# A change to a kernel

A Trainium2 kernel in raw Bass. Each change is traced through the code before it is run; then its result is given, and at the end why.

## The inputs

From the reference program:

~~~python
kernel_name = 'mk_sandwich_d1_jaxref_r8_8aa103'
_drawn_inputs = setup_inputs
def setup_inputs(seed: int=0):
    np.random.seed(seed)
    _w = jnp.asarray
    def _L0_attn_setup():
        import jax, jax.numpy as jnp
        import numpy as np
        B, N, D = (2, 256, 128)
        H, QH, DH = (8, 16, 64)
        SOFTCLAMP = 50.0
        def _rmsnorm(x, w):
            eps = jnp.finfo(x.dtype).eps
            return x * jax.lax.rsqrt(jnp.mean(x * x, axis=-1, keepdims=True) + eps) * w
        def _l2norm(x):
            n = jnp.maximum(jnp.linalg.norm(x, axis=-1, keepdims=True), 1e-12)
            return x / n
        def _mh_rmsnorm(x, gamma):
            scale = (gamma + 1.0) * np.sqrt(x.shape[-1]).astype(np.float32)
            return _l2norm(x) * scale[None, :, None, :]
        key = jax.random.key(seed)
        ks = jax.random.split(key, 7)
        return {'tokens': jax.random.normal(ks[0], (B, N, D), jnp.float32), 'norm_w': jnp.ones((D,), jnp.float32) + 0.02 * jax.random.normal(ks[1], (D,), jnp.float32), 'Wq': 0.02 * jax.random.normal(ks[2], (D, QH * DH), jnp.float32), 'Wkv': 0.02 * jax.random.normal(ks[3], (D, 2 * H * DH), jnp.float32), 'Wout': 0.02 * jax.random.normal(ks[4], (H * DH, D), jnp.float32), 'q_gamma': 0.02 * jax.random.normal(ks[5], (QH, DH), jnp.float32), 'k_gamma': 0.02 * jax.random.normal(ks[6], (H, DH), jnp.float32)}
    _L0_attn_in = _L0_attn_setup()
    def _L0_ffn_setup():
        import jax, jax.numpy as jnp
        import numpy as np
        B, N, D = (4, 256, 128)
        SPARSITY = 0.01
        key = jax.random.key(seed)
        k1, k2, k3 = jax.random.split(key, 3)
        x = jax.random.normal(k1, (B, N, D), dtype=jnp.float32)
        spatial = jax.random.normal(k2, (D, D), dtype=jnp.float32) * 0.02
        freq = jnp.fft.fft(spatial, axis=-1)
        k = int(D * SPARSITY)
        mag = jnp.abs(freq)
        kth = jax.lax.top_k(mag, k)[0][:, -1:]
        w_sparse = jnp.where(mag >= kth, freq, 0.0 + 0j)
        bias = jax.random.normal(k3, (D,), dtype=jnp.float32) * 0.01
        return {'x': x, 'w_freq_real': jnp.real(w_sparse).astype(jnp.float32), 'w_freq_imag': jnp.imag(w_sparse).astype(jnp.float32), 'bias': bias}
    _L0_ffn_in = _L0_ffn_setup()
    _d = {'L0_attn_tokens': _L0_attn_in['tokens'], 'L0_attn_norm_w': _L0_attn_in['norm_w'], 'L0_attn_Wq': _L0_attn_in['Wq'], 'L0_attn_Wkv': _L0_attn_in['Wkv'], 'L0_attn_Wout': _L0_attn_in['Wout'], 'L0_attn_q_gamma': _L0_attn_in['q_gamma'], 'L0_attn_k_gamma': _L0_attn_in['k_gamma'], 'L0_ffn_w_freq_real': _L0_ffn_in['w_freq_real'], 'L0_ffn_w_freq_imag': _L0_ffn_in['w_freq_imag'], 'L0_ffn_bias': _L0_ffn_in['bias']}
    _x0 = _d['L0_attn_tokens']
    _d['L0_attn_tokens'] = jax.random.normal(jax.random.fold_in(jax.random.key(seed), 1), (8, 512, 128), dtype=_x0.dtype)
    del _x0
    return _d
def setup_inputs(seed=0):
    import zlib
    import numpy as np
    out = dict(_drawn_inputs(seed))
    spreads = {}
    factors = {'L0_attn_q_gamma': 4.608, 'L0_attn_k_gamma': 4.689, 'L0_ffn_bias': 4.166}
    for name, (base, spread) in spreads.items():
        noise = np.random.default_rng([zlib.crc32(name.encode()), seed]).standard_normal(out[name].shape)
        drawn = base * np.exp(spread * noise) if base else spread * noise
        out[name] = jnp.asarray(drawn.astype(out[name].dtype))
    for name, factor in factors.items():
        out[name] = (out[name] * factor).astype(out[name].dtype)
    return out
~~~

## The kernel

This version passes the check below. Parts that the changes do not touch are left out, as marked.

~~~python
import concourse.bass as bass
from concourse import mybir
from contextlib import ExitStack
FP32 = mybir.dt.float32
FP16 = mybir.dt.float16
INT32 = mybir.dt.int32
ALU = mybir.AluOpType
ACT = mybir.ActivationFunctionType
AX = mybir.AxisListType
P = 128
B, N, D = 8, 512, 128
KH, G, DH = 8, 2, 64
T = N // P
QW, KW = KH * G * DH, KH * DH
X_SCALE, W_SCALE = 64.0, 1024.0
V_SCALE = X_SCALE
EXP_BIAS = 4.5
QK_SCALE = 256.0
EPS_LN, EPS_RMS = 1e-5, 1.1920928955078125e-07
SOFTCLAMP = 50.0
UNITS = 3
P_AT = [[0, 512], [1024, 1408], [1792, 2176], [2048, 2432]]
P_LEN = 2560
P_DVE = 1536
RN_STEPS = 3 + 3 * 3
PJ, TR = 4, 4
def wait(eng, sem, value):
    if isinstance(value, int) and value <= 0:
        return
    eng.wait_ge(sem, value)
def wait_apart(eng, sem, value, steps):
    wait(eng, sem, value)
    if not isinstance(value, int):
        eng.sem_inc(steps, 1)
def min_batch(n):
    return min(n, B) if isinstance(n, int) else n
def build(nc, x, norm_w, wq, wkv, wout, q_gamma, k_gamma, w_real, w_imag, bias, dft, out):
    x_t = x.rearrange("b (t p) d -> b p t d", p=P)
    out_t = out.rearrange("b (t p) d -> b p t d", p=P)
    ctx = ExitStack()
    with ctx:
        def sb(name, shape, dtype=FP32):
            return ctx.enter_context(nc.sbuf_tensor(name, shape, dtype))
        def sem(name):
            return ctx.enter_context(nc.semaphore(name))
        w_hi = sb("w_hi", [P, QW + 2 * KW], FP16)
        w_lo = sb("w_lo", [P, QW + 2 * KW], FP16)
        w_top = sb("w_top", [P, 1]); w_max = sb("w_max", [1, 1]); w_guard = sb("w_guard", [1, 1])
        w_big = sb("w_big", [P, 1])
        w_unit = sb("w_unit", [P, 1]); w_unit2 = sb("w_unit2", [P, 1])
        norm_floor = sb("norm_floor", [P, 1])
        exp_bias = sb("exp_bias", [P, 1])
        w_out = sb("w_out", [P, 4, D])
        nw_col = sb("nw_col", [P, 1])
        mix = sb("mix", [P, P])
        bias_all = sb("bias_all", [P, P])
        ones_row = sb("ones_row", [1, P])
        ident = sb("ident", [P, P])
        ident16 = sb("ident16", [P, P], FP16)
        ones8 = sb("ones8", [KH, P])
        g8m = sb("g8m", [KH, 1]); g8g = sb("g8g", [KH, 1]); g8r = sb("g8r", [KH, 1])
        m8b = sb("m8b", [KH, KH])
        gain = sb("gain", [P, QW])
        clamp = sb("clamp", [P, KH])
        minus_half = sb("minus_half", [P, T])
# ... lines 66 to 76 left out
        rn = sb("rn", [P, 2, 24])
        qn = sb("qn", [P, QW])
        kn = sb("kn", [P, KW])
        qs = [sb(f"qs{i}", [P, KH * G, 2, DH], FP16) for i in range(2)]
# ... lines 81 to 90 left out
        g8, g8a, g8n = small[3:]
        g8b = qn[0:KH, :].rearrange("p (h d) -> p h d", h=KH)
        tables = raw[1][:, 0:3 * P].rearrange("p (k n) -> p k n", k=3)
        wf = raw[1][:, 3 * P:5 * P].rearrange("p (k n) -> p k n", k=2)
# ... lines 95 to 101 left out
        oT = sb("oT", [P, T, 4, P])
        attn = sb("attn", [P, T, D])
        xres = sb("xres", [P, T, D])
        z2 = sb("z2", [P, T, D])
        x1 = xres
        xn3 = z2
        x3T = sb("x3T", [P, T * P])
        y = attn
        z4 = z2
        res = z2
        ln = [[sb(f"ln{k}_{i}", [P, T, w] if w > 1 else [P, T]) for i, w in enumerate((6, 2, 1, 1))]
              for k in range(3)]
        score = [ctx.enter_context(nc.psum_tensor(f"score{i}", [P, 2, 512], FP32)) for i in range(2)]
        acc = ctx.enter_context(nc.psum_tensor("acc", [P, G, 512], FP32))
        bank = [ctx.enter_context(nc.psum_tensor(f"bank{i}", [P, 512], FP32)) for i in range(2)]
        bank16 = [bk[:].bitcast(FP16) for bk in bank]
        acc_o = acc[:, :, 0:T * (DH + 1)].rearrange("p g (t c) -> p g t c", c=DH + 1)
        s_const = sem("s_const"); s_setup = sem("s_setup"); s_gp = sem("s_gp"); s_pe0 = sem("s_pe0")
        s_w = sem("s_w"); s_tab = sem("s_tab"); s_g = sem("s_g"); s_g8 = sem("s_g8"); s_wabs = sem("s_wabs"); s_wout = sem("s_wout")
        ve_steps = sem("ve_steps"); gp_steps = sem("gp_steps")
        x_loaded = [sem("x_even_loaded"), sem("x_odd_loaded")]; r_loaded = sem("r_loaded"); res_free = sem("res_free")
        st_done = [sem(f"st{k}_done") for k in range(4)]
        mv_done = [sem(f"mv{k}_done") for k in range(4)]
        ve_done = [sem(f"ve{k}_done") for k in range(4)]
        rs_done = [sem(f"rs{k}_done") for k in range(4)]
        xn_done = sem("xn_done"); xt_done = sem("xt_done"); xt_copied = sem("xt_copied")
        pj_done = sem("pj_done"); pj_copied = sem("pj_copied")
        vhi_done = sem("vhi_done"); sq_done = sem("sq_done"); sqk_done = sem("sqk_done"); ssq_done = sem("ssq_done"); rn_chain = sem("rn_chain")
        qn_done = sem("qn_done"); qg_done = sem("qg_done")
        xlo_copied = sem("xlo_copied"); vlo_done = sem("vlo_done")
        phi_done = sem("phi_done"); plo_done = sem("plo_done"); s_wn = sem("s_wn"); s_wp = sem("s_wp")
# ... lines 133 to 137 left out
        ot_done = sem("ot_done"); ot_copied = sem("ot_copied"); op_done = sem("op_done")
        op_copied = sem("op_copied"); z2_done = sem("z2_done"); x1_done = sem("x1_done")
        xn3_done = sem("xn3_done"); ft_done = sem("ft_done"); ft_copied = sem("ft_copied")
        ff_done = sem("ff_done"); y_done = sem("y_done"); z4_done = sem("z4_done")
        res_done = sem("res_done")
        block = ctx.enter_context(nc.Block())
        def batches(eng, iteration):
            iteration(0, 0, True, False, True)
            with eng.Fori(1, B - 3, 2) as b:
                iteration(b, 1, True, True, True)
                iteration(b + 1, 0, True, True, True)
            iteration(B - 3, 1, True, True, True)
            iteration(B - 2, 0, True, True, False)
            iteration(B - 1, 1, False, True, False)
        @block.sync
        def _(sp):
            sp.sem_inc(res_free, 16)
            sp.dma_start(xin[0][:], x_t[0]).then_inc(x_loaded[0], 16)
            sp.dma_start(prob[0][:, 0:QW], wq).then_inc(s_w, 16)
# ... lines 157 to 167 left out
            def load_next(b, par):
                wait(sp, xn_done, T * (b + 1))
                sp.dma_start(xin[par][:], x_t[b + 2]).then_inc(x_loaded[par], 16)
            def load_residual(b):
                wait(sp, res_done, b)
                sp.dma_start(xres[:], x_t[b]).then_inc(r_loaded, 16)
            def store(p):
                wait(sp, res_done, p + 1)
                sp.dma_start(out_t[p], res[:]).then_inc(res_free, 16)
            def iteration(b, par, prep):
                if prep:
                    load_next(b, par)
                load_residual(b)
                if not (isinstance(b, int) and b == 0):
                    store(b - 1)
# ... lines 183 to 189 left out
            store(B - 1)
            sp.wait_ge(res_free, 16 * (B + 1))
        @block.tensor
        def _(pe):
            def setup():
# ... lines 195 to 210 left out
                pe.matmul(bank[1][:, P:2 * P], wr, msin, start=False, stop=True).then_inc(s_pe0, 1)
                pe.wait_ge(s_setup, 4)
                pe.matmul(bank[0][:, 0:P], ones_row[:], bias_row, start=True, stop=True).then_inc(s_pe0, 1)
                pe.wait_ge(s_setup, 6)
                pe.matmul(bank[1][:, 0:P], a_t[:, 0, :], cos, start=True, stop=False)
                pe.matmul(bank[1][:, 0:P], a_t[:, 1, :], msin, start=False, stop=True).then_inc(s_pe0, 1)
            def x_transpose(nb):
                wait(pe, tr_copied, TR * T * nb - 1)
                wait(pe, xn_done, T * (nb + 1))
                for t in range(T):
                    mm = pe.transpose(bank[0][:, t * P:(t + 1) * P], xn[:, t, :], ident[:])
                mm.then_inc(xt_done, 1)
            def project(nb, t, looped, post, half):
# ... lines 224 to 227 left out
                for c in (2 * half, 2 * half + 1):
                    if c >= 2:
                        wait(pe, pj_copied, PJ * n + c - 1)
                    elif t == 0:
                        wait(pe, tr_copied, 16 * nb)
# ... lines 233 to 236 left out
                    else:
                        wait(pe, pj_copied, PJ * n - 1 + c)
                    tile, cols = slice(t * P, (t + 1) * P), slice(c * 512, (c + 1) * 512)
                    pe.matmul(bank[c % 2][:], xT_hi[:, tile], w_hi[:, cols], start=True, stop=False)
# ... lines 241 to 244 left out
            def transposes(nb, t, looped, post, half):
                n, p = T * nb + t, nb - 2
                wait(pe, lo_done, 2 * (n + 1))
                for c in (2 * half, 2 * half + 1):
                    if c >= 2:
                        wait(pe, tr_copied, TR * n + c - 1)
                    elif t == 0:
                        wait(pe, pj_copied, PJ * (n + (2 if looped else 3)) + 3 + c)
                    elif looped and t == 1:
                        wait(pe, pj_copied, PJ * (n + 2) + 3 + c)
                    elif post and t == 2:
                        wait(pe, *((ft_copied, p + 1), (y_done, p + 1))[c])
                    else:
                        wait(pe, tr_copied, TR * n - 1 + c)
                    for k in range(8):
                        h, half = 4 * (c - 2) + k // 2, k % 2
                        src = qs[t % 2][:, 8 * c + k] if c < 2 else ks[t % 2][:, h, half:half + 2]
                        mm = pe.transpose(bank16[c % 2][:, k * P:(k + 1) * P],
                                          src.rearrange("p s d -> p (s d)"), ident16[:])
                    mm.then_inc(tr_done, 1)
            def scores(b, par, h, u):
                q = KH * b + h
                if h == 0 and u == 0:
                    wait(pe, tr_copied, 16 * (b + 1))
                wait(pe, tanh_done, UNITS * q + u - 1)
                s = score[(UNITS * h + u) % 2]
                for j, at in (((0, 0),), ((1, 0),), ((2, 0), (3, 256)))[u]:
                    for half in range(2):
                        for g in range(G):
                            mm = pe.matmul(s[:, g, at:at + N - j * P], kT[par][:, 2 * h + half, j * P:(j + 1) * P],
                                           qT[par][:, G * h + g, j * P:N], start=(half == 0), stop=(half == 1))
                mm.then_inc(s_done, 1)
# ... lines 277 to 295 left out
            def o_transposes(p, prep, half):
                if half == 0:
                    wait(pe, o_done, KH * (p + 1))
                for t in (2 * half, 2 * half + 1):
                    if half == 1:
                        wait(pe, ot_copied, T * p + t - 1)
                    elif prep:
                        wait(pe, pj_copied, PJ * (T * (p + 2) + 1) + 3 + t)
                    for c in range(4):
                        mm = pe.transpose(bank[t % 2][:, c * P:(c + 1) * P],
                                          otok[:, t, c * P:(c + 1) * P], ident[:])
                    mm.then_inc(ot_done, 1)
            def out_project(p):
                if isinstance(p, int) and p == 0:
                    pe.wait_ge(s_wout, 1)
                wait(pe, ot_copied, T * (p + 1))
                for t in range(T):
                    for c in range(4):
                        mm = pe.matmul(bank[0][:, t * P:(t + 1) * P], oT[:, t, c, :], w_out[:, c, :],
                                       start=(c == 0), stop=(c == 3))
                mm.then_inc(op_done, 1)
            def f_transpose(p, prep):
                wait(pe, xn3_done, T * (p + 1))
                if prep:
                    wait(pe, tr_copied, TR * (T * (p + 2) + 1) + 3)
                for t in range(T):
                    mm = pe.transpose(bank[0][:, t * P:(t + 1) * P], xn3[:, t, :], ident[:])
                mm.then_inc(ft_done, 1)
            def f_mix(p, prep):
                wait(pe, ft_copied, p + 1)
                if prep:
                    wait(pe, tr_copied, TR * (T * (p + 2) + 1) + 4)
                for t in range(T):
                    mm = pe.matmul(bank[1][:, t * P:(t + 1) * P], x3T[:, t * P:(t + 1) * P], mix[:],
                                   start=True, stop=True)
                mm.then_inc(ff_done, 1)
# ... lines 332 to 355 left out
            def iteration(b, par, prep, post, ahead):
                for h in range(KH):
                    for u in range(UNITS):
                        scores(b, par, h, u)
                        extra(b, h, u, prep, post, ahead)
                    for g in range(G):
                        if h >= 1:
                            values(b, par, h - 1, g)
                        elif post:
                            values(b - 1, 1 - par, KH - 1, g)
                        if g == 0:
                            extra(b, h, 3, prep, post, ahead)
            setup()
            pe.wait_ge(s_setup, 8)
            x_transpose(0)
            for t in range(T):
# ... lines 372 to 386 left out
        def _(act):
            def x_copy(nb):
                wait(act, xt_done, nb + 1)
                wait(act, pj_done, 16 * nb)
                act.activation(xT_hi[:], bank[0][:], ACT.Copy, scale=X_SCALE).then_inc(xt_copied, 1)
            def p_copy(nb, npar, t, half):
                n = T * nb + t
                for c in (2 * half, 2 * half + 1):
                    wait(act, pj_done, PJ * n + c + 1)
                    if c == 0:
                        wait(act, qn_done, 2 * (n - 1))
                    if c == 2:
                        wait(act, ssq_done, 2 * (n - 1))
                        act.activation(sqk[t % 2][:], bank[0][:], ACT.Square).then_inc(sqk_done, 1)
                    if c < 3:
                        act.copy(raw[t % 2][:, c * 512:(c + 1) * 512], bank[c % 2][:]).then_inc(pj_copied, 1)
                    else:
                        wait(act, vlo_done, n - 1)
                        act.activation(vf[t % 2][:].rearrange("p h d -> p (h d)"), bank[1][:],
                                       ACT.Copy, scale=1.0 / W_SCALE).then_inc(pj_copied, 1)
            def v_high(nb, npar, t):
                n = T * nb + t
                wait(act, pj_copied, PJ * n + 4)
                if t == 0:
                    wait(act, av_done, KH * (nb - 1))
                act.copy(vs[npar][:, t, :, 0:DH], vf[t % 2][:]).then_inc(vhi_done, 1)
            def t_copy(nb, npar, t, half):
                n = T * nb + t
                for c in (2 * half, 2 * half + 1):
                    wait(act, tr_done, TR * n + c + 1)
                    if c in (0, 2):
                        wait(act, s_done, 24 * (nb - 1))
                    dst = (qT if c < 2 else kT)[npar]
                    h = 8 * (c % 2)
                    act.copy(dst[:, h:h + 8, t * P:(t + 1) * P],
                             bank16[c % 2].rearrange("p (h n) -> p h n", n=P)).then_inc(tr_copied, 1)
            def o_copy(p, half):
                for t in (2 * half, 2 * half + 1):
                    wait(act, ot_done, T * p + t + 1)
                    act.copy(oT[:, t].rearrange("p c n -> p (c n)"), bank[t % 2][:]).then_inc(ot_copied, 1)
            def tanh(b, h, u):
                q = KH * b + h
                if u == 0:
                    wait(act, plo_done, 2 * (q - 1))
                wait(act, s_done, UNITS * q + u + 1)
                w = 512 if u == 0 else 384
                at = P_AT[u][0]
                act.activation(prob[h % 2][:, at:at + 2 * w].rearrange("p (g n) -> p g n", g=G),
                               score[(UNITS * h + u) % 2][:, :, 0:w], ACT.Tanh,
                               scale=clamp[:, h:h + 1]).then_inc(tanh_done, 1)
            def exp(b, h):
                q = KH * b + h
                wait(act, tanh_done, UNITS * (q + 1))
                act.activation(prob[h % 2][:], prob[h % 2][:], ACT.Exp, bias=exp_bias[:, 0:1],
                               scale=SOFTCLAMP * DH ** -0.5).then_inc(exp_done, 1)
            def attn_copy(p):
                wait(act, op_done, p + 1)
                act.copy(attn[:].rearrange("p t d -> p (t d)"), bank[0][:]).then_inc(op_copied, 1)
            def f_copy(p):
                wait(act, ft_done, p + 1)
                act.copy(x3T[:], bank[0][:]).then_inc(ft_copied, 1)
# ... lines 448 to 471 left out
            def iteration(b, par, prep, post, ahead):
                for h in range(KH):
                    for u in range(UNITS):
                        tanh(b, h, u)
                        extra(b, par, h, u, prep, post, ahead)
                    exp(b, h)
                    extra(b, par, h, 3, prep, post, ahead)
# ... lines 479 to 483 left out
            for t in range(T):
                for half in range(2):
                    t_copy(0, 0, t, half)
            x_copy(1)
            batches(act, iteration)
            for half in range(2):
                o_copy(B - 1, half)
            attn_copy(B - 1)
            f_copy(B - 1)
        @block.gpsimd
        def _(gp):
            gp.memset(ident[:], 0.0).then_inc(s_gp, 1)
            gp.wait_ge(s_gp, 1)
            gp.affine_select(out=ident[:], in_=ident[:], compare_op=ALU.not_equal, fill=1.0, base=0,
                             pattern=[[-1, P]], channel_multiplier=1).then_inc(s_const, 1)
            gp.memset(minus_half[:], -0.5).then_inc(s_const, 1)
            gp.memset(ones_row[:], 1.0).then_inc(s_const, 1)
            gp.memset(ones8[:], 1.0).then_inc(s_const, 1)
            gp.memset(exp_bias[:], EXP_BIAS).then_inc(s_const, 1)
            gp.memset(ident16[:], 0.0).then_inc(s_gp, 1)
            gp.wait_ge(s_gp, 2)
            gp.affine_select(out=ident16[:], in_=ident16[:], compare_op=ALU.not_equal, fill=1.0, base=0,
                             pattern=[[-1, P]], channel_multiplier=1).then_inc(s_const, 1)
            for i in range(2):
                gp.memset(vs[i][:, :, :, DH:DH + 2], 1.0).then_inc(s_const, 1)
            def rstd(k, batch, ve, rs, mv, scale, eps):
                wait_apart(gp, mv_done[k], T * (batch + 1), gp_steps)
                gp.tensor_scalar(ve[:], mv[:, :, 1], scale, eps, ALU.mult, ALU.add).then_inc(ve_done[k], 1)
                wait(gp, ve_done[k], batch + 1)
                gp.tensor_tensor(rs[:], ve[:], minus_half[:, 0:T], ALU.pow).then_inc(rs_done[k], 1)
            def rstd_first(nb):
                rstd(0, nb, ve1, rs1, mv1, 1.0 + EPS_RMS, EPS_LN * EPS_RMS)
            def rstd_post(k, p):
                rstd(k, p, ln[k - 1][2], ln[k - 1][3], ln[k - 1][1], 1.0, EPS_LN)
            def squares(nb, t):
                n = T * nb + t
                wait(gp, pj_copied, PJ * n + 2)
                wait(gp, ssq_done, 2 * n)
                gp.tensor_tensor(sq[:], raw[t % 2][:, 0:QW], raw[t % 2][:, 0:QW], ALU.mult).then_inc(sq_done, 1)
            def gains(nb, t):
                n = T * nb + t
                wait(gp, qn_done, 2 * n + 1)
                gp.tensor_tensor(qn[:], qn[:], gain[:], ALU.mult).then_inc(qg_done, 1)
            def v_low(nb, npar, t):
                n = T * nb + t
                wait(gp, vhi_done, n + 1)
                gp.tensor_tensor(vs[npar][:, t, :, DH + 2:], vf[t % 2][:], vs[npar][:, t, :, 0:DH],
                                 ALU.subtract).then_inc(vlo_done, 1)
            def mask(b, h):
                q = KH * b + h
                wait_apart(gp, exp_done, q + 1, gp_steps)
                pr = prob[h % 2]
                blocks = (pr[:, 0:1024].rearrange("p (g n) -> p g n", g=G)[:, :, 0:P],
                          pr[:, 1024:2560].rearrange("p (j g n) -> p j g n", j=2, g=G)[:, :, :, 0:P],
                          pr[:, 1792:2560].rearrange("p (g n) -> p g n", g=G)[:, :, 256:256 + P])
                for k, blk in enumerate(blocks):
                    gp.affine_select(out=blk, in_=blk, compare_op=ALU.is_ge, fill=0.0, base=0,
                                     pattern=[[0, 2], [0, 2], [1, P]] if k == 1 else [[0, 2], [1, P]],
                                     channel_multiplier=-1).then_inc(mask_done, 1)
            def p_low(b, h):
                q = KH * b + h
                wait(gp, phi_done, q + 1)
                gp.tensor_tensor(p_lo[:, P_DVE:], prob[h % 2][:, P_DVE:], p_hi[:, P_DVE:], ALU.subtract)\
                  .then_inc(plo_done, 1)
            def apply(dst, src, k, done):
                for t in range(T):
                    gp.tensor_scalar(dst[:, t, :], src[:, t, :], ln[k][1][:, t, 0:1], ln[k][3][:, t:t + 1],
                                     ALU.subtract, ALU.mult).then_inc(done, 1)
            def first_residual(p):
                wait_apart(gp, rs_done[1], p + 1, gp_steps)
                wait_apart(gp, res_free, 16 * (p + 1), gp_steps)
                apply(z2, attn, 0, z2_done)
                wait(gp, z2_done, T * (p + 1))
                wait(gp, r_loaded, 16 * (p + 1))
                gp.tensor_tensor(x1[:], z2[:], xres[:], ALU.add).then_inc(x1_done, 1)
            def mix_norm(p):
                wait_apart(gp, x1_done, p + 1, gp_steps)
                wait_apart(gp, rs_done[2], p + 1, gp_steps)
                apply(xn3, x1, 1, xn3_done)
            def second_residual(p):
                wait_apart(gp, rs_done[3], p + 1, gp_steps)
                apply(z4, y, 2, z4_done)
                wait(gp, z4_done, T * (p + 1))
                gp.tensor_tensor(res[:], res[:], x1[:], ALU.add).then_inc(res_done, 1)
            def iteration(b, par, prep, post, ahead):
                for h in range(KH):
                    if post and h == 5:
                        rstd_post(2, b - 1)
                        mix_norm(b - 1)
                    if prep and h in (2, 3, 5, 6):
                        gains(b + 1, {2: 0, 3: 1, 5: 2, 6: 3}[h])
                    if h >= 1:
                        p_low(b, h - 1)
                    elif post:
                        p_low(b - 1, KH - 1)
                    if prep and h in (0, 1, 3, 4):
                        squares(b + 1, {0: 0, 1: 1, 3: 2, 4: 3}[h])
                    if prep and 2 <= h <= 5:
                        v_low(b + 1, 1 - par, h - 2)
                    if ahead and h == 6:
                        rstd_first(b + 2)
                    if post and h == 3:
                        rstd_post(1, b - 1)
                    if post and h == 4:
                        first_residual(b - 1)
                    if post and h == 7:
                        rstd_post(3, b - 1)
                        second_residual(b - 1)
                    mask(b, h)
            rstd_first(0)
            for m in range(2):
                for t in (2 * m, 2 * m + 1):
                    squares(0, t)
                    v_low(0, 0, t)
                gp.wait_ge(s_setup, 3)
                for t in (2 * m, 2 * m + 1):
                    gains(0, t)
            rstd_first(1)
            batches(gp, iteration)
            p_low(B - 1, KH - 1)
            rstd_post(1, B - 1)
            first_residual(B - 1)
            rstd_post(2, B - 1)
            mix_norm(B - 1)
            rstd_post(3, B - 1)
            second_residual(B - 1)
        @block.vector
        def _(ve):
            def setup():
                ve.wait_ge(s_w, 48)
                ve.tensor_scalar(w_all, w_all, nw_col[:, 0:1], None, ALU.mult).then_inc(s_wn, 1)
                ve.wait_ge(s_wn, 1)
                ve.scalar_tensor_tensor(out=w_abs, in0=w_all, scalar=-1.0, in1=w_all, op0=ALU.mult,
                                        op1=ALU.max).then_inc(s_wabs, 1)
                ve.wait_ge(s_wabs, 1)
                ve.tensor_reduce(w_top[:], w_abs, AX.X, ALU.max).then_inc(s_wn, 1)
                ve.wait_ge(s_g, 48)
                ve.tensor_scalar(gk8p, gk8, 1.0, None, ALU.add).then_inc(s_g8, 1)
                ve.wait_ge(s_g8, 1)
                ve.scalar_tensor_tensor(out=g8.rearrange("p (g d) -> p g d", g=G), in0=gq8, scalar=1.0,
                                        in1=gk8p, op0=ALU.add, op1=ALU.mult).then_inc(s_g8, 1)
                ve.wait_ge(s_g8, 2)
                ve.scalar_tensor_tensor(out=g8a, in0=g8, scalar=-1.0, in1=g8, op0=ALU.mult,
                                        op1=ALU.max).then_inc(s_g8, 1)
                ve.wait_ge(s_g8, 3)
                ve.tensor_reduce(g8m[:], g8a, AX.X, ALU.max).then_inc(s_g8, 1)
                ve.wait_ge(s_g8, 4)
                ve.tensor_scalar(g8g[:], g8m[:], 1e-30, None, ALU.max).then_inc(s_g8, 1)
                ve.wait_ge(s_g8, 5)
                ve.reciprocal(g8r[:], g8g[:]).then_inc(s_g8, 1)
                ve.wait_ge(s_g8, 6)
                ve.tensor_scalar(g8n, g8, g8r[:, 0:1], None, ALU.mult).then_inc(s_g8, 1)
                ve.tensor_scalar(m8b[:], ident[0:KH, 0:KH], g8g[:, 0:1], DH / SOFTCLAMP / QK_SCALE ** 2,
                                 ALU.mult, ALU.mult)
                ve.wait_ge(s_g8, 7)
                ve.tensor_tensor(g8b, g8n.rearrange("p (o d) -> p o d", o=1).broadcast_to([KH, KH, P]),
                                 ident[0:KH, 0:KH].rearrange("p (h o) -> p h o", o=1)
                                 .broadcast_to([KH, KH, P]), ALU.mult).then_inc(s_g8, 1)
                ve.wait_ge(s_wp, 1)
                ve.tensor_reduce(w_max[:], score[1][0:1, 0, 0:P], AX.X, ALU.max).then_inc(s_wn, 1)
                ve.wait_ge(s_wn, 3)
                ve.tensor_scalar(w_guard[:], w_max[:], 1e-20, None, ALU.max).then_inc(s_wn, 1)
                ve.wait_ge(s_wp, 2)
# ... lines 647 to 649 left out
                ve.wait_ge(s_wn, 6)
                ve.tensor_scalar(w_all, w_all, w_unit[:, 0:1], W_SCALE, ALU.mult, ALU.mult).then_inc(s_wn, 1)
                ve.tensor_scalar(w_unit2[:], w_unit[:], 1e-12 * X_SCALE * W_SCALE, None, ALU.mult)\
                  .then_inc(s_wn, 1)
                ve.wait_ge(s_wn, 8)
                ve.tensor_tensor(norm_floor[:], w_unit2[:], w_unit2[:], ALU.mult).then_inc(s_setup, 1)
                ve.tensor_copy(w_hi[:], w_all).then_inc(s_wn, 1)
                ve.wait_ge(s_wn, 9)
                ve.tensor_tensor(w_lo[:], w_all, w_hi[:], ALU.subtract).then_inc(s_setup, 1)
                ve.wait_ge(s_tab, 80)
                ve.tensor_scalar(w_out[:], w_out[:], w_big[:, 0:1], 1.0 / V_SCALE, ALU.mult, ALU.mult)\
                  .then_inc(s_wout, 1)
                ve.wait_ge(s_pe0, 1)
                ve.tensor_copy(gain[:], score[0][:].rearrange("p a b -> p (a b)")).then_inc(s_setup, 1)
                ve.tensor_copy(clamp[:], bank[0][:, 0:KH]).then_inc(s_setup, 1)
                ve.wait_ge(s_pe0, 2)
                ve.tensor_copy(a_t[:, 0, :], bank[1][:, 0:P]).then_inc(s_setup, 1)
                ve.tensor_copy(a_t[:, 1, :], bank[1][:, P:2 * P]).then_inc(s_setup, 1)
                ve.wait_ge(s_pe0, 3)
                ve.tensor_copy(bias_all[:], bank[0][:, 0:P]).then_inc(s_setup, 1)
                ve.wait_ge(s_pe0, 4)
                ve.tensor_scalar(mix[:], bank[1][:, 0:P], 1.0 / D, None, ALU.mult).then_inc(s_setup, 1)
            def stats(k, batch, src, st, mv):
                for t in range(T):
                    ve.bn_stats(st[:, t, :], src[:, t, :]).then_inc(st_done[k], 1)
                for t in range(T):
                    wait_apart(ve, st_done[k], T * batch + t + 1, ve_steps)
                    ve.bn_aggr(mv[:, t, :], st[:, t, :]).then_inc(mv_done[k], 1)
            def apply(dst, src, mv, rs, done):
                for t in range(T):
                    ve.tensor_scalar(dst[:, t, :], src[:, t, :], mv[:, t, 0:1], rs[:, t:t + 1],
                                     ALU.subtract, ALU.mult).then_inc(done, 1)
            def stats_first(nb, npar):
                wait(ve, x_loaded[npar], 8 * nb + 16 - 8 * npar)
                wait(ve, xn_done, T * nb)
                stats(0, nb, xin[npar], st1, mv1)
            def norm_first(nb, npar):
                wait(ve, rs_done[0], nb + 1)
                wait(ve, xt_done, nb)
                apply(xn, xin[npar], mv1, rs1, xn_done)
            def sum_squares(nb, t):
                n = T * nb + t
                wait(ve, sqk_done, n + 1)
                ve.tensor_reduce(ssq[:, t % 2, QW // DH:], sqk[t % 2][:].rearrange("p (h d) -> p h d", d=DH),
                                 AX.X, ALU.add).then_inc(ssq_done, 1)
                wait(ve, sq_done, n + 1)
                ve.tensor_reduce(ssq[:, t % 2, 0:QW // DH], sq[:].rearrange("p (h d) -> p h d", d=DH),
                                 AX.X, ALU.add).then_inc(ssq_done, 1)
            def inverse_norms(nb, m):
                pair, step = 2 * nb + m, 0
                def then(ins):
                    nonlocal step
                    step += 1
                    ins.then_inc(rn_chain, 1)
                    wait(ve, rn_chain, RN_STEPS * pair + step)
                wait(ve, ssq_done, 4 * (pair + 1))
                then(ve.tensor_scalar(ssg[:], ssq[:].rearrange("p t h -> p (t h)"), norm_floor[:, 0:1],
                                      QK_SCALE ** -2, ALU.max, ALU.mult))
                ve.tensor_scalar(ssh[:], ssg[:], -0.5, None, ALU.mult)
                then(ve.tensor_scalar(bits[:], ssg[:].bitcast(INT32), 1, None, ALU.logical_shift_right))
                y = rn[:].rearrange("p t h -> p (t h)")
                then(ve.tensor_scalar(y.bitcast(INT32), bits[:], -1.0, float(0x5F3759DF), ALU.mult, ALU.add))
                for k in range(3):
                    then(ve.tensor_tensor(ysq[:], y, y, ALU.mult))
                    then(ve.tensor_tensor(yxx[:], ysq[:], ssh[:], ALU.mult))
                    then(ve.scalar_tensor_tensor(out=y, in0=yxx[:], scalar=1.5, in1=y, op0=ALU.add,
                                                 op1=ALU.mult))
            def norm_qk(nb, t):
                n = T * nb + t
                wait(ve, lo_done, 2 * n)
                nq = QW // DH
                r = rn[:, t % 2].rearrange("p (h o) -> p h o", o=1)
                ve.tensor_tensor(qn[:].rearrange("p (h d) -> p h d", d=DH),
                                 raw[t % 2][:, 0:QW].rearrange("p (h d) -> p h d", d=DH),
                                 r[:, 0:nq].broadcast_to([P, nq, DH]), ALU.mult).then_inc(qn_done, 1)
                ve.tensor_tensor(kn[:].rearrange("p (h d) -> p h d", d=DH),
                                 raw[t % 2][:, QW:].rearrange("p (h d) -> p h d", d=DH),
                                 r[:, nq:].broadcast_to([P, KH, DH]), ALU.mult).then_inc(qn_done, 1)
            def x_low(nb):
                wait(ve, xt_copied, nb + 1)
                wait(ve, pj_done, 16 * nb)
                ve.scalar_tensor_tensor(out=xT_lo[:], in0=bank[0][:], scalar=X_SCALE, in1=xT_hi[:],
                                        op0=ALU.mult, op1=ALU.subtract).then_inc(xlo_copied, 1)
            def split_p(b, h):
                q = KH * b + h
                wait(ve, mask_done, 3 * (q + 1))
                wait(ve, av_done, q)
                ve.tensor_copy(p_hi[:], prob[h % 2][:]).then_inc(phi_done, 1)
                wait(ve, phi_done, q + 1)
                ve.tensor_tensor(p_lo[:, 0:P_DVE], prob[h % 2][:, 0:P_DVE], p_hi[:, 0:P_DVE], ALU.subtract)\
                  .then_inc(plo_done, 1)
            def split_k(nb, t):
                n = T * nb + t
                k = kn[:].rearrange("p (h d) -> p h d", d=DH)
                wait(ve, qn_done, 2 * n + 2)
                wait(ve, tr_done, TR * (n - 1))
                ve.tensor_copy(ks[t % 2][:, :, 0], k).then_inc(hi_done, 1)
                ve.tensor_copy(ks[t % 2][:, :, 2], k).then_inc(hi_done, 1)
                wait(ve, hi_done, 3 * n + 1)
                ve.tensor_tensor(ks[t % 2][:, :, 1], k, ks[t % 2][:, :, 0], ALU.subtract)\
                  .then_inc(lo_done, 1)
            def split_q(nb, t):
                n = T * nb + t
                q = qn[:].rearrange("p (h d) -> p h d", d=DH)
                wait(ve, qg_done, n + 1)
                ve.tensor_copy(qs[t % 2][:, :, 0], q).then_inc(hi_done, 1)
                wait(ve, hi_done, 3 * n + 3)
                ve.tensor_tensor(qs[t % 2][:, :, 1], q, qs[t % 2][:, :, 0], ALU.subtract)\
                  .then_inc(lo_done, 1)
            def weigh(b, par, h):
                q = KH * b + h
                wait(ve, av_done, q + 1)
                wait(ve, og_done, q)
                ve.reciprocal(rden[:], acc_o[:, :, :, DH]).then_inc(rden_done, 1)
                wait(ve, rden_done, q + 1)
                wait(ve, o_done, q)
                ve.tensor_tensor(og[:], acc_o[:, :, :, 0:DH],
                                 rden[:].rearrange("p g (t o) -> p g t o", o=1).broadcast_to([P, G, T, DH]),
                                 ALU.mult).then_inc(og_done, 1)
                wait(ve, og_done, q + 1)
                if h == 0:
                    wait(ve, ot_done, T * b)
                ve.tensor_tensor(otok[:, :, h * DH:(h + 1) * DH], og[:, 0], og[:, 1], ALU.add)\
                  .then_inc(o_done, 1)
            def attn_stats(p):
                wait(ve, op_copied, p + 1)
                stats(1, p, attn, ln[0][0], ln[0][1])
            def x1_stats(p):
                wait(ve, x1_done, p + 1)
                stats(2, p, x1, ln[1][0], ln[1][1])
            def mix_out(p):
                wait(ve, ff_done, p + 1)
                ve.tensor_tensor(y[:], bank[1][:].rearrange("p (t d) -> p t d", d=D),
                                 bias_all[:].rearrange("p (o d) -> p o d", o=1).broadcast_to([P, T, D]),
                                 ALU.add).then_inc(y_done, 1)
                wait(ve, y_done, p + 1)
                stats(3, p, y, ln[2][0], ln[2][1])
            def iteration(b, par, prep, post, ahead):
                nb = b + 1
                for h in range(KH):
                    if prep and h == 0:
                        x_low(nb)
                    if ahead and h == 6:
                        stats_first(b + 2, par)
                    if ahead and h == 7:
                        norm_first(b + 2, par)
                    if h >= 2:
                        weigh(b, par, h - 2)
                    elif post:
                        weigh(b - 1, 1 - par, KH - 2 + h)
                    if post and h == 6:
                        mix_out(b - 1)
                    if h >= 1:
                        split_p(b, h - 1)
                    elif post:
                        split_p(b - 1, KH - 1)
                    if prep and h == 1:
                        sum_squares(nb, 0)
                    if prep and h in (2, 3, 5, 6):
                        t = {2: 0, 3: 1, 5: 2, 6: 3}[h]
                        split_k(nb, t)
                        split_q(nb, t)
                    if post and h == 3:
                        attn_stats(b - 1)
                    if prep and h in (2, 5):
                        norm_qk(nb, {2: 1, 5: 3}[h])
                    if prep and h in (1, 3, 4):
                        sum_squares(nb, {1: 1, 3: 2, 4: 3}[h])
                    if prep and h in (1, 4):
                        inverse_norms(nb, h // 4)
                        norm_qk(nb, 2 * (h // 4))
                    if post and h == 4:
                        x1_stats(b - 1)
            ve.wait_ge(s_const, 8)
            stats_first(0, 0)
            setup()
            norm_first(0, 0)
            x_low(0)
            for m in range(2):
                sum_squares(0, 2 * m)
                sum_squares(0, 2 * m + 1)
                inverse_norms(0, m)
                for t in (2 * m, 2 * m + 1):
                    norm_qk(0, t)
                    split_k(0, t)
                    split_q(0, t)
            stats_first(1, 1)
            norm_first(1, 1)
            batches(ve, iteration)
            weigh(B - 1, (B - 1) % 2, KH - 2)
            split_p(B - 1, KH - 1)
            weigh(B - 1, (B - 1) % 2, KH - 1)
            attn_stats(B - 1)
            x1_stats(B - 1)
            mix_out(B - 1)
_INS = ["L0_attn_tokens", "L0_attn_norm_w", "L0_attn_Wq", "L0_attn_Wkv", "L0_attn_Wout",
        "L0_attn_q_gamma", "L0_attn_k_gamma", "L0_ffn_w_freq_real", "L0_ffn_w_freq_imag", "L0_ffn_bias"]
def kernel(**inputs):
    import numpy as _np
    import concourse.bacc as _bacc
    from concourse import mybir as _mybir
    from concourse.bass_utils import run_bass_kernel_spmd as _run
    nc = _bacc.Bacc("TRN2", target_bir_lowering=False, num_devices=1)
    arrays, args = {}, []
    for name in _INS:
        a = _np.ascontiguousarray(inputs[name])
        arrays[f"in_{name}_dram"] = a
        args.append(nc.dram_tensor(f"in_{name}_dram", a.shape, _mybir.dt.from_np(a.dtype), kind="ExternalInput").ap())
    angle = 2 * _np.pi / 128 * (_np.outer(_np.arange(128), _np.arange(128)) % 128)
    table = _np.stack([_np.cos(angle), _np.sin(angle), -_np.sin(angle)]).astype(_np.float32)
    arrays["dft_dram"] = table
    args.append(nc.dram_tensor("dft_dram", table.shape, _mybir.dt.float32, kind="ExternalInput").ap())
    o = nc.dram_tensor("out_0_dram", (8, 512, 128), _mybir.dt.float32, kind="ExternalOutput").ap()
    build(nc, *args, o)
    r = _run(nc, [arrays], core_ids=[0])
    return r.results[0]["out_0_dram"]
~~~

## The check

Each version is built for the chip and then run in the instruction-level simulator with its race detector on. The run must end, and the outputs must be finite and agree with the reference within bounds. A version can fail by a data race, a semaphore race, a deadlock, NaN or inf, wrong values, a read of memory that it has not written, or a refusal by the build. The simulator fills memory that was never written with NaN and refuses most reads of bytes that still belong to an earlier tile.

## Change 1, to the kernel above

~~~diff
--- before.py
+++ after.py
@@ -21,7 +21,7 @@
 UNITS = 3
 P_AT = [[0, 512], [1024, 1408], [1792, 2176], [2048, 2432]]
 P_LEN = 2560
-P_DVE = 1536
+P_DVE = 1024
 RN_STEPS = 3 + 3 * 3
 PJ, TR = 4, 4
 def wait(eng, sem, value):
@@ -520,10 +520,6 @@
                 wait(gp, pj_copied, PJ * n + 2)
                 wait(gp, ssq_done, 2 * n)
                 gp.tensor_tensor(sq[:], raw[t % 2][:, 0:QW], raw[t % 2][:, 0:QW], ALU.mult).then_inc(sq_done, 1)
-            def gains(nb, t):
-                n = T * nb + t
-                wait(gp, qn_done, 2 * n + 1)
-                gp.tensor_tensor(qn[:], qn[:], gain[:], ALU.mult).then_inc(qg_done, 1)
             def v_low(nb, npar, t):
                 n = T * nb + t
                 wait(gp, vhi_done, n + 1)
@@ -545,33 +541,15 @@
                 wait(gp, phi_done, q + 1)
                 gp.tensor_tensor(p_lo[:, P_DVE:], prob[h % 2][:, P_DVE:], p_hi[:, P_DVE:], ALU.subtract)\
                   .then_inc(plo_done, 1)
-            def apply(dst, src, k, done):
-                for t in range(T):
-                    gp.tensor_scalar(dst[:, t, :], src[:, t, :], ln[k][1][:, t, 0:1], ln[k][3][:, t:t + 1],
-                                     ALU.subtract, ALU.mult).then_inc(done, 1)
             def first_residual(p):
-                wait_apart(gp, rs_done[1], p + 1, gp_steps)
-                wait_apart(gp, res_free, 16 * (p + 1), gp_steps)
-                apply(z2, attn, 0, z2_done)
                 wait(gp, z2_done, T * (p + 1))
                 wait(gp, r_loaded, 16 * (p + 1))
                 gp.tensor_tensor(x1[:], z2[:], xres[:], ALU.add).then_inc(x1_done, 1)
-            def mix_norm(p):
-                wait_apart(gp, x1_done, p + 1, gp_steps)
-                wait_apart(gp, rs_done[2], p + 1, gp_steps)
-                apply(xn3, x1, 1, xn3_done)
             def second_residual(p):
-                wait_apart(gp, rs_done[3], p + 1, gp_steps)
-                apply(z4, y, 2, z4_done)
                 wait(gp, z4_done, T * (p + 1))
                 gp.tensor_tensor(res[:], res[:], x1[:], ALU.add).then_inc(res_done, 1)
             def iteration(b, par, prep, post, ahead):
                 for h in range(KH):
-                    if post and h == 5:
-                        rstd_post(2, b - 1)
-                        mix_norm(b - 1)
-                    if prep and h in (2, 3, 5, 6):
-                        gains(b + 1, {2: 0, 3: 1, 5: 2, 6: 3}[h])
                     if h >= 1:
                         p_low(b, h - 1)
                     elif post:
@@ -586,8 +564,10 @@
                         rstd_post(1, b - 1)
                     if post and h == 4:
                         first_residual(b - 1)
+                        rstd_post(2, b - 1)
+                    if post and h == 6:
+                        rstd_post(3, b - 1)
                     if post and h == 7:
-                        rstd_post(3, b - 1)
                         second_residual(b - 1)
                     mask(b, h)
             rstd_first(0)
@@ -595,16 +575,12 @@
                 for t in (2 * m, 2 * m + 1):
                     squares(0, t)
                     v_low(0, 0, t)
-                gp.wait_ge(s_setup, 3)
-                for t in (2 * m, 2 * m + 1):
-                    gains(0, t)
             rstd_first(1)
             batches(gp, iteration)
             p_low(B - 1, KH - 1)
             rstd_post(1, B - 1)
             first_residual(B - 1)
             rstd_post(2, B - 1)
-            mix_norm(B - 1)
             rstd_post(3, B - 1)
             second_residual(B - 1)
         @block.vector
@@ -725,6 +701,8 @@
                 ve.tensor_tensor(kn[:].rearrange("p (h d) -> p h d", d=DH),
                                  raw[t % 2][:, QW:].rearrange("p (h d) -> p h d", d=DH),
                                  r[:, nq:].broadcast_to([P, KH, DH]), ALU.mult).then_inc(qn_done, 1)
+                wait(ve, qn_done, 2 * n + 1)
+                ve.tensor_tensor(qn[:], qn[:], gain[:], ALU.mult).then_inc(qg_done, 1)
             def x_low(nb):
                 wait(ve, xt_copied, nb + 1)
                 wait(ve, pj_done, 16 * nb)
@@ -774,6 +752,17 @@
             def attn_stats(p):
                 wait(ve, op_copied, p + 1)
                 stats(1, p, attn, ln[0][0], ln[0][1])
+            def attn_norm(p):
+                wait(ve, rs_done[1], p + 1)
+                wait(ve, res_free, 16 * (p + 1))
+                apply(z2, attn, ln[0][1], ln[0][3], z2_done)
+            def mix_norm(p):
+                wait(ve, x1_done, p + 1)
+                wait(ve, rs_done[2], p + 1)
+                apply(xn3, x1, ln[1][1], ln[1][3], xn3_done)
+            def y_norm(p):
+                wait(ve, rs_done[3], p + 1)
+                apply(z4, y, ln[2][1], ln[2][3], z4_done)
             def x1_stats(p):
                 wait(ve, x1_done, p + 1)
                 stats(2, p, x1, ln[1][0], ln[1][1])
@@ -805,6 +794,12 @@
                         split_p(b - 1, KH - 1)
                     if prep and h == 1:
                         sum_squares(nb, 0)
+                    if post and h == 4:
+                        attn_norm(b - 1)
+                    if post and h == 5:
+                        mix_norm(b - 1)
+                    if post and h == 7:
+                        y_norm(b - 1)
                     if prep and h in (2, 3, 5, 6):
                         t = {2: 0, 3: 1, 5: 2, 6: 3}[h]
                         split_k(nb, t)
@@ -840,8 +835,11 @@
             split_p(B - 1, KH - 1)
             weigh(B - 1, (B - 1) % 2, KH - 1)
             attn_stats(B - 1)
+            attn_norm(B - 1)
             x1_stats(B - 1)
+            mix_norm(B - 1)
             mix_out(B - 1)
+            y_norm(B - 1)
 _INS = ["L0_attn_tokens", "L0_attn_norm_w", "L0_attn_Wq", "L0_attn_Wkv", "L0_attn_Wout",
         "L0_attn_q_gamma", "L0_attn_k_gamma", "L0_ffn_w_freq_real", "L0_ffn_w_freq_imag", "L0_ffn_bias"]
 def kernel(**inputs):
~~~

### Trace

1. Hunks in order.
- `P_DVE` goes from 1536 to 1024: it moves the column split of `p_lo` between the vector and gpsimd queues.
- gpsimd `gains` is removed, with its wait on `qn_done` and its increment of `qg_done`.
- gpsimd `apply`, `mix_norm` and the apply halves of `first_residual` and `second_residual` are removed (`z2`, `xn3`, `z4`; `rs_done`, `res_free`).
- gpsimd loop: `rstd_post(2)` moves to h=4, before `mask(b, 4)`; `rstd_post(3)` moves to h=6.
- gpsimd prologue: `wait_ge(s_setup, 3)` and `gains(0, t)` are removed; the tail loses `mix_norm`.
- vector `norm_qk` gains the in-place multiply of `qn` by `gain`.
- vector gets `attn_norm`, `mix_norm`, `y_norm`, at h=4, 5, 7 and in the tail.

2. `P_DVE`. Vector writes `p_lo[:, 0:1024]`, gpsimd `p_lo[:, 1024:]`. Together they cover all 2560 columns, each still giving one `plo_done` increment. Gpsimd waits `phi_done >= q+1`, and the vector issues that copy after `av_done >= q`, so the old `p_lo` readers are finished. Closed.

3. Does the new multiply have its inputs? `qn` is written, `qn_done` rises to 2n+1, and `wait(ve, qn_done, 2 * n + 1)` follows. Both increments come from the vector queue, the `qn` one first. `gain` is written in `setup` with the third `s_setup` increment. The tensor queue waits `s_setup >= 8` before `x_transpose(0)`; then come `xt_done`, ACT's `xt_copied`, and the vector's `x_low(0)` wait. That chain closes the read of `gain`. Dtypes are FP32 and all operands are in SBUF on 128 partitions. The next overwrite of `qn` waits `lo_done >= 2n`. `split_q` still waits `qg_done >= n+1`, now met from its own queue. Closed.

4. Post chain. `ln[k]` is `(6, 2, 1, 1)`, so index 1 is mean/variance and 3 the rstd, and the vector `apply(dst, src, mv, rs, done)` is called in that order. `attn_norm` writes `z2` after `res_free >= 16(p+1)`, which includes the store of p-1 (plus the initial 16). Gpsimd reads `z2` after `z2_done >= 4(p+1)`. `mix_norm` overwrites the same bytes as `xn3` after `x1_done >= p+1`, so that read has finished. `y_norm` overwrites them as `z4` after `mix_out` waited on `ff_done`, which follows the tensor queue's read in `f_transpose`. `res` adds in place after `z4_done`. Closed.

5. Can the moved `rstd_post(2)` deadlock? At h=4 gpsimd now waits `mv_done[2]` before `mask(b, 4)`. The vector at h=4 runs `weigh(b, 2)`, `split_p(b, 3)`, `attn_norm`, `sum_squares(nb, 3)`, `inverse_norms`, `norm_qk(nb, 2)`, `x1_stats`. Gpsimd inputs it needs (`rs_done[1]` at h=3, `squares(b+1, 3)`, `first_residual`) are all issued before `rstd_post(2)`. The printed waiter on `mask(b, 4)` is `split_p(b, 4)`, at vector h=5, already behind these items in program order before the change. At h=6, `mix_out` precedes `split_p(b, 5)`, and gpsimd's `p_low(b, 5)` precedes `rstd_post(3)`; at h=7, `y_norm` finds `rs_done[3]` given. No cycle in the printed lines. The placement of tensor and ACT helpers in `extra` is left out, so this rests on the order the vector already had.

6. What ordering did the removed `gains` carry? The question concerns `norm_qk`, which reads `raw[t % 2][:, QW:]` to make `kn` and waits on no `pj_copied`. ACT at c=2 issues `Square` into `sqk` with `sqk_done`, and only then `act.copy(raw[t % 2][:, 1024:1536], bank[0])` with `pj_copied`. So `sqk_done` does not cover that copy; ACT may still be executing it.

7. Prologue, old order, pair m=0. Gpsimd: `squares(0,0)`, `v_low(0,0,0)`, `squares(0,1)`, `v_low(0,0,1)`, then `gains(0,0)`. `v_low(0,0,1)` waits `vhi_done >= 2`; ACT's `v_high` for t=1 waits `pj_copied >= 4+4 = 8`, which includes the c=2 copy of t=1 (value 7). Then `qg_done = 1` came from `gains(0,0)`, and the vector's `split_q(0,0)` waited for it before `norm_qk(0,1)`. The read of `raw[1][:, 1024:]` was ordered by that path.

8. Prologue, new order. Vector: `sum_squares(0,0)` waits `sqk_done >= 1`, `sq_done >= 1`. `sum_squares(0,1)` waits `sqk_done >= 2`, `sq_done >= 2`. The second `sq_done` comes from `squares(0,1)`, which waited `pj_copied >= 6`: chunks 0 and 1 of t=1 only. The preceding `v_low(0,0,0)` covers t=0 only. `inverse_norms(0,0)` waits `ssq_done >= 4` and its own `rn_chain`. `norm_qk(0,0)` waits `lo_done >= 0` (skipped) and `qn_done >= 1`, its own. Its `raw[0][:, 1024:]` is safe, since `sqk_done = 2` lies after ACT's t=0 copy and ACT completes in order.

9. Then `split_k(0,0)`: `qn_done >= 2` (own), `tr_done >= -4` (skipped), `hi_done >= 1` (own). `split_q(0,0)`: `qg_done >= 1`, now own, `hi_done >= 3` (own). `norm_qk(0,1)`: `lo_done >= 2` (own), then `qn` and `kn` read `raw[1]`. The `kn` read of columns 1024 to 1535 thus has no edge after ACT's copy that raises `pj_copied` to 7. The last event heard from ACT is `sqk_done = 2`, issued just before it. The vector prologue is fully printed, so no left-out line adds a wait there. The ~20 vector instructions between make the copy likely to have landed, but elapsed time is not an order: the Trainium skill's big-picture page says the engines run in parallel and synchronise only through semaphores.

10. Other tiles. For t=3, `split_k(0,2)` waits `tr_done >= 4`, whose relation to the projection of t=3 lies in left-out lines. In the loop, `norm_qk(nb, 1)` at h=2 follows `split_p(b, 1)`, which hears `exp_done` through `mask_done`; whether ACT's copy precedes that `exp` lies in `extra`. The ACT overwrite of `raw` still waits `qn_done >= 2(n-1)`, which covers the vector reads.

11. Weighing. The post chain, the moved rstd calls and the in-place gain multiply close. The removed `gains` took with it the edge from ACT's third-chunk copy of t=1 to the vector's `kn` read, in the first pair of the prologue. The two accesses are to the same SBUF bytes with nothing ordering them on any schedule. Values would probably still be right by timing, so the race detector is where the version is expected to stop: a data race on `raw[1][:, 1024:1536]`.

Verdict before the run: it fails with a data race (chance of passing: 10 in 100).

### Result

The version failed with a data race.

~~~text
RaceCondition: Single-core race (core 0)
READ(raw1) without proper synchronization with prior op WRITE(raw1) which is Activation instruction #11, but this READ is only synchronized with Activation instructions through #10.
Prior Instruction I-7119 : ACT TensorCopy out=[dt.float32@raw1_set+1024:[[1536, 128], [1, 512]]] in=[dt.float32@bank0_set:[[512, 128], [1, 512]]]  update:S[pj_copied]++1
Current Instruction I-9375 : DVE TensorTensor out=[dt.float32@kn_set:[[512, 128], [1, 512]]] in=[dt.float32@raw1_set+1024:[[1536, 128], [1, 512]], dt.float32@rn_set+40:[[48, 128], [1, 8], [0, 64]]] op=AluOpType.mult  update:S[qn_done]++1
~~~

## Trying a fix

Step 9 found this: the DVE read of `raw1` columns 1024 to 1535 into `kn` hears Activation only through #10, the `Square`, while #11 writes them and raises `pj_copied` to 7. `norm_qk` must wait `pj_copied >= PJ * n + 3`, which covers every tile.

~~~diff
--- before.py
+++ after.py
@@ -699,4 +699,5 @@
                                  raw[t % 2][:, 0:QW].rearrange("p (h d) -> p h d", d=DH),
                                  r[:, 0:nq].broadcast_to([P, nq, DH]), ALU.mult).then_inc(qn_done, 1)
+                wait(ve, pj_copied, PJ * n + 3)
                 ve.tensor_tensor(kn[:].rearrange("p (h d) -> p h d", d=DH),
                                  raw[t % 2][:, QW:].rearrange("p (h d) -> p h d", d=DH),
~~~

For t=1 the wait is for 7, the increment of the third-chunk copy itself. ACT alone raises `pj_copied`, in order, so no later increment can stand in. That copy follows the `Square` already awaited through `sqk_done`, with no wait between them, so no new deadlock arises. The remaining risk is a second fault in the moved normalisations or behind the left-out `extra` lines; the printed orders close, so a pass is likely. Chance of passing: 87 in 100.

The patched version passed the check.

The pass confirms that the wait supplies the missing order and that no second fault shows in the simulator; the patched version was not run on a chip. It cures the fault and keeps the whole change, though the wait is also laid on tiles where no race was shown. "must wait" is too strong: the same wait in `sum_squares` would also order the read.

## Why change 1 failed

The rule is in the Trainium skill's big-picture page: engines run in parallel, and only semaphores order them. Before the change, `split_q(0,0)` waited for gpsimd's `gains(0,0)`, which stood behind `v_low(0,0,1)` and so behind the whole projection of t=1. A chip is exposed too, since the vector engine could read columns not yet written; no run on a chip is shown.

The trace in hindsight. The forecast before the run was right, and steps 6 to 9 decided it. The counts hold on recount: 6 from `squares(0,1)`, 7 for the copy, 8 for the old path through `v_low(0,0,1)`. One sentence of step 9 is too strong: the vector prologue is not fully printed, since lines 647 to 649 of its `setup` are left out. They run before `norm_first(0, 0)`, so they add no wait between `sum_squares(0,1)` and the `kn` product, and the conclusion of step 9 stands. The "~20" vector instructions of step 9 come to 24 from the first reduce of `sum_squares(0,1)` to the `qn` product.

Step 5 says that `split_p(b, 4)` was behind all the listed items before the change; that is false of `attn_norm`, which change 1 first put on the vector queue, and it holds for the others. Step 5 rested partly on `extra`, left out; the patched version keeps the same post chain and completes, which settles its deadlock doubt for the simulator. Step 10's doubts on t=3 and the loop rested on left-out lines; the new wait covers every tile, so whether those reads raced before is not shown.

To carry over. When work moves from another engine into the consumer's own queue, list what that engine had waited for before its signal: here the removed `qg_done` hop also carried the order of ACT's last `raw` copy, and a semaphore raised one instruction before that copy does not replace it.
